# A change to a kernel

A Trainium2 kernel in Tile for eight cores. Each change is traced through the code before it is run; then its result is given, and at the end why.

## The inputs

From the reference program:

~~~python
kernel_name = 'mk_xattn_ffn_d1_seqx_r4_24dd10'
~~~

The reference program's inputs, by name, type and shape, before any split over the cores:

~~~text
x: bfloat16 [4, 512, 512]
ctx_512: bfloat16 [4, 512, 128]
L0_ffn_gate_w: bfloat16 [8, 512]
L0_ffn_w1: bfloat16 [8, 512, 352]
L0_ffn_w2: bfloat16 [8, 352, 512]
L0_ffn_w3: bfloat16 [8, 512, 352]
L0_ffn_sw1: bfloat16 [512, 352]
L0_ffn_sw2: bfloat16 [352, 512]
L0_ffn_sw3: bfloat16 [512, 352]
~~~

## The kernel

This version passes the check below.

~~~python
import concourse.bass as bass
import concourse.tile as tile
from concourse import mybir
from concourse.libnrt import PhysicalAddress, get_dma_mask_from_physical, logical_to_physical_core_id
BF = mybir.dt.bfloat16
F32 = mybir.dt.float32
I32 = mybir.dt.int32
U32 = mybir.dt.uint32
ACT = mybir.ActivationFunctionType
OP = mybir.AluOpType
PE, ACTE, DVE, POOL, SP = (mybir.EngineType.PE, mybir.EngineType.Activation, mybir.EngineType.DVE,
                           mybir.EngineType.Pool, mybir.EngineType.SP)
NB = 2
NG = 8
GJ = 4
D = 16
E = 512
T = 512
H = 352
NE = 8
NCH = 22
SCH = 3
def input_shard_spec():
    return {
        "x": (("core_a", "core_b"), "hbm", None),
        "ctx_512": (("core_a", "core_b"), None, None),
    }
def kernel(tc: tile.TileContext, ins: dict, outs: list) -> None:
    nc = tc.nc
    x, ctx = ins["x"], ins["ctx_512"]
    gate_w = ins["L0_ffn_gate_w"]
    w1, w3, w2 = ins["L0_ffn_w1"], ins["L0_ffn_w3"], ins["L0_ffn_w2"]
    sw1, sw3, sw2 = ins["L0_ffn_sw1"], ins["L0_ffn_sw3"], ins["L0_ffn_sw2"]
    out = outs[0]
    with (
        tc.sbuf_pool(name="const", bufs=1) as cp,
        tc.sbuf_pool(name="work", bufs=2) as wp,
        tc.sbuf_pool(name="pexp", bufs=3) as pp,
        tc.psum_pool(name="ps_s", bufs=2) as ps_s,
        tc.psum_pool(name="ps_m", bufs=1) as ps_m,
        tc.psum_pool(name="ps_h", bufs=2) as ps_h,
    ):
        x_sb = cp.tile([128, NB, E], BF, name="x_sb")
        c_sb = cp.tile([128, 4, 128], BF, name="c_sb")
        g_sb = cp.tile([8, E], BF, name="g_sb")
        xr = x[0].rearrange("(b p) e -> b p e", p=128)
        nc.sync.dma_start(out=x_sb[:, 0, :], in_=xr[0])
        nc.scalar.dma_start(out=c_sb[:], in_=ctx[0].rearrange("(c p) e -> p c e", p=128))
        nc.sync.dma_start(out=x_sb[:, 1, :], in_=xr[1])
        nc.sync.dma_start(out=g_sb[:], in_=gate_w[:, :])
        w1s = cp.tile([128, 4, NE * H + H], BF, name="w1s")
        w3s = cp.tile([128, 4, NE * H + H], BF, name="w3s")
        w2s = cp.tile([128, NCH + SCH, E], BF, name="w2s")
        w2f = w2.rearrange("e h d -> (e h) d").rearrange("(c p) d -> p c d", p=128)
        nc.sync.dma_start(out=w1s[:, :, NE * H:], in_=sw1.rearrange("(p c) h -> p c h", c=4))
        nc.sync.dma_start(out=w3s[:, :, NE * H:], in_=sw3.rearrange("(p c) h -> p c h", c=4))
        nc.sync.dma_start(out=w2s[:, NCH:NCH + 2, :], in_=sw2[0:256].rearrange("(c p) d -> p c d", p=128))
        nc.sync.dma_start(out=w2s[0:96, NCH + 2, :], in_=sw2[256:352])
        for e in range(NE):
            nc.sync.dma_start(out=w1s[:, :, e * H:(e + 1) * H], in_=w1[e].rearrange("(p c) h -> p c h", c=4))
            nc.sync.dma_start(out=w3s[:, :, e * H:(e + 1) * H], in_=w3[e].rearrange("(p c) h -> p c h", c=4))
            if e % 2 == 0:
                lo, hi = (e // 2) * 6, min((e // 2) * 6 + 6, NCH)
                nc.sync.dma_start(out=w2s[:, lo:hi, :], in_=w2f[:, lo:hi, :])
        ident = cp.tile([128, 128], BF, name="ident")
        nc.gpsimd.memset(ident[:], 1.0)
        nc.gpsimd.affine_select(out=ident[:], in_=ident[:], compare_op=OP.is_equal, fill=0.0,
                                base=0, pattern=[[-1, 128]], channel_multiplier=1)
        iota8 = cp.tile([128, 8], F32, name="iota8")
        nc.gpsimd.iota(iota8[:], pattern=[[1, 8]], base=0, channel_multiplier=0,
                       allow_small_or_imprecise_dtypes=True)
        kx = cp.tile([128, 4, NG, 32], BF, name="kx")
        nc.gpsimd.memset(kx[:, :, :, 16:32], 0.0)
        nc.gpsimd.memset(kx[:, :, :, 16:17], 1.0)
        nc.scalar.copy(kx[:, :, :, 0:16], c_sb[:].rearrange("p c (g d) -> p c g d", d=16))
        xq = cp.tile([128, NB, 2, 4, 4, 32], BF, name="xq")
        for b in range(NB):
            for G in range(2):
                nc.gpsimd.memset(xq[:, b, G, :, :, 16:32], 0.0)
        esel = cp.tile([128, NE, H], BF, name="esel")
        nc.gpsimd.memset(esel[:], 1.0)
        nc.gpsimd.affine_select(out=esel[:], in_=esel[:], compare_op=OP.is_equal, fill=0.0,
                                base=0, pattern=[[-1, NE], [0, H]], channel_multiplier=1)
        cpad = cp.tile([128, NB, 128], BF, name="cpad")
        nc.gpsimd.memset(cpad[:], 0.0)
        def rstd_of(var, tag):
            v = wp.tile([128, 1], F32, tag=tag + "v")
            vh = wp.tile([128, 1], F32, tag=tag + "vh")
            yi = wp.tile([128, 1], I32, tag=tag + "yi")
            a = wp.tile([128, 1], F32, tag=tag + "a")
            ys = [wp.tile([128, 1], F32, tag=tag + f"y{i}", name=f"{tag}y{i}") for i in range(3)]
            nc.vector.tensor_scalar(v[:], var, 1e-5, None, OP.add)
            nc.vector.tensor_scalar(vh[:], v[:], 0.5, None, OP.mult)
            nc.vector.tensor_scalar(yi[:], v[:].bitcast(I32), 1, None, OP.arith_shift_right)
            nc.vector.tensor_scalar(ys[0][:].bitcast(I32), yi[:], -1.0, float(0x5F3759DF), OP.mult, OP.add)
            y = ys[0]
            for i in (1, 2):
                nc.vector.tensor_scalar(a[:], y[:], y[:], vh[:], OP.mult, OP.mult)
                nc.vector.tensor_scalar(ys[i][:], a[:], 1.5, y[:], OP.subtract, OP.mult)
                y = ys[i]
            return y
        def layernorm(src, dsts, tag):
            st = wp.tile([128, 6], F32, tag=tag + "st")
            mv = wp.tile([128, 2], F32, tag=tag + "mv")
            nc.vector.bn_stats(st[:], src)
            nc.vector.bn_aggr(mv[:], st[:])
            r = rstd_of(mv[:, 1:2], tag)
            for dst, part in dsts:
                nc.vector.tensor_scalar(dst, part, mv[:, 0:1], r[:], OP.subtract, OP.mult)
        kT = cp.tile([128, 2, T], BF, name="kT")
        qT = cp.tile([128, NB, 2, 4, 128], BF, name="qT")
        ones = cp.tile([128, 1], BF, name="ones")
        nc.gpsimd.memset(ones[:], 1.0)
        def k_transposes():
            tp = ps_h.tile([128, 2, T], BF, tag="h", name="tpk")
            for G in range(2):
                for c in range(4):
                    nc.tensor.transpose(tp[:, G, c * 128:(c + 1) * 128], kx[:, c, G * 4:G * 4 + 4, :], ident[:])
            nc.scalar.copy(kT[:], tp[:])
        def q_norm(b):
            xv = x_sb[:, b, :].rearrange("p (G r i d) -> p G i r d", G=2, r=4, i=4)
            layernorm(x_sb[:, b, :], [(xq[:, b, G, :, :, 0:16], xv[:, G]) for G in range(2)], "n")
        def q_transposes(b, split):
            tp = ps_h.tile([128, 2, 4, 128], BF, tag="h", name="tpq")
            for G in range(2):
                for i in range(4):
                    nc.tensor.transpose(tp[:, G, i, :], xq[:, b, G, i].rearrange("p r d -> p (r d)"), ident[:])
            nc.vector.tensor_copy(qT[:, b], tp[:])
        K2_LIMIT = 182.0
        flag = cp.tile([1, 1], I32, name="flag")
        def guard_flag():
            sq = wp.tile([128, 32, 16], F32, tag="sq", bufs=1)
            k2 = wp.tile([128, 32], F32, tag="k2", bufs=1)
            km = wp.tile([128, 1], F32, tag="km", bufs=1)
            fl = wp.tile([128, 1], BF, tag="fl", bufs=1)
            nc.scalar.activation(sq[:], c_sb[:].rearrange("p c (g d) -> p (c g) d", d=16), ACT.Square)
            nc.vector.tensor_reduce(k2[:], sq[:], axis=mybir.AxisListType.X, op=OP.add)
            nc.vector.tensor_reduce(km[:], k2[:], axis=mybir.AxisListType.X, op=OP.max)
            nc.vector.tensor_scalar(fl[:], km[:], K2_LIMIT, None, OP.is_le)
            fp = ps_h.tile([1, 1], F32, tag="h", name="fp")
            nc.tensor.matmul(fp[:], lhsT=fl[:], rhs=ones[:], start=True, stop=True)
            nc.vector.tensor_copy(flag[:], fp[:])
            return nc.values_load(flag[0:1, 0:1], engines=[PE, DVE], min_val=0, max_val=128)
        def guard(b, safe_rows):
            with tc.If(safe_rows < 128):
                mx = wp.tile([128, 2, 4, 4], F32, tag="mx", bufs=1)
                for half in range(2):
                    for i in range(4):
                        for p in range(2):
                            s_ps = ps_s.tile([128, 2, T], F32, tag="s", name="g_ps")
                            for rr in range(2):
                                r0 = 32 * (2 * p + rr)
                                nc.tensor.matmul(s_ps[:, rr, :], lhsT=qT[r0:r0 + 32, b, half, i, :],
                                                 rhs=kT[r0:r0 + 32, half, :], start=True, stop=True)
                            nc.vector.tensor_reduce(mx[:, half, i, 2 * p:2 * p + 2], s_ps[:],
                                                    axis=mybir.AxisListType.X, op=OP.max)
                nc.vector.tensor_scalar(xq[:, b, :, :, :, 16], mx[:], -1.0, None, OP.mult)
                q_transposes(b, False)
        y1 = cp.tile([128, NB, E], F32, name="y1")
        tiles = [(b, half, i, p) for b in range(NB) for half in range(2) for i in range(4) for p in range(2)]
        s_of, p_of, o_of = {}, {}, {}
        def qk(j):
            b, half, i, p = tiles[j]
            s_of[j] = s_ps = ps_s.tile([128, 2, 4, 128], F32, tag="s", name="s_ps")
            for c in range(4):
                for rr in range(2):
                    r0 = 32 * (2 * p + rr)
                    nc.tensor.matmul(s_ps[:, rr, c, :],
                                     lhsT=kT[r0:r0 + 32, half, c * 128:(c + 1) * 128],
                                     rhs=qT[r0:r0 + 32, b, half, i, :],
                                     start=True, stop=True)
        def expo(j):
            p_of[j] = pe = pp.tile([128, 2, 4, 128], BF, tag="p", name="pe")
            nc.scalar.activation(pe[:], s_of.pop(j)[:], ACT.Exp, scale=0.25)
        def pv(j):
            b, half, i, p = tiles[j]
            if (i, p) == (0, 0):
                o_of[0] = ps_m.tile([128, 16, 17], F32, tag="o", name="o_ps")
            o_ps, pe = o_of[0], p_of.pop(j)
            for rr in range(2):
                for c in range(4):
                    nc.tensor.matmul(o_ps[:, (2 * p + rr) * 4 + i, :], lhsT=pe[:, rr, c, :],
                                     rhs=kx[:, c, half * 4 + 2 * p + rr, 0:17], start=(c == 0), stop=(c == 3))
            if (i, p) == (3, 1):
                r = wp.tile([128, 16], F32, tag="r")
                at = wp.tile([128, 16, D], F32, tag="at")
                nc.vector.reciprocal(r[:], o_ps[:, :, 16])
                nc.vector.tensor_tensor(at[:], o_ps[:, :, 0:16], r[:].unsqueeze(2).to_broadcast([128, 16, D]), OP.mult)
                sl = slice(half * 256, half * 256 + 256)
                nc.vector.tensor_tensor(y1[:, b, sl], at[:].rearrange("p h d -> p (h d)"), x_sb[:, b, sl], OP.add)
        gT = cp.tile([128, 4, 8], BF, name="gT")
        def gate_setup():
            tp = ps_h.tile([128, 4, 8], BF, tag="h", name="tpg")
            gr = g_sb[:].rearrange("e (p c) -> e c p", c=4)
            for c in range(4):
                nc.tensor.transpose(tp[:, c, :], gr[:, c, :], ident[0:8, 0:8])
            nc.vector.tensor_copy(gT[:], tp[:])
        x2T = cp.tile([128, NB, 4, 128], BF, name="x2T")
        cT = cp.tile([128, NB, 128], BF, name="cT")
        def route(b):
            xn2 = wp.tile([128, E], BF, tag="xn2")
            layernorm(y1[:, b, :], [(xn2[:], y1[:, b, :])], "m")
            yield
            xr2 = xn2[:].rearrange("p (d c) -> p c d", c=4)
            tp = ps_h.tile([128, 4, 128], BF, tag="h", name="tpx")
            for c in range(4):
                nc.tensor.transpose(tp[:, c, :], xr2[:, c, :], ident[:])
            nc.vector.tensor_copy(x2T[:, b], tp[:])
            yield
            lg = ps_h.tile([128, 8], F32, tag="h", name="lg")
            for c in range(4):
                nc.tensor.matmul(lg[:], lhsT=x2T[:, b, c, :], rhs=gT[:, c, :], start=(c == 0), stop=(c == 3))
            th = wp.tile([128, 8], F32, tag="th")
            s = wp.tile([128, 8], F32, tag="sg")
            m8 = wp.tile([128, 8], F32, tag="m8")
            i8 = wp.tile([128, 8], U32, tag="i8")
            idf = wp.tile([128, 2], F32, tag="idf")
            den = wp.tile([128, 1], F32, tag="den")
            rc = wp.tile([128, 1], F32, tag="rc")
            wk = wp.tile([128, 2], F32, tag="wk")
            e1 = wp.tile([128, 8], F32, tag="e1")
            e2 = wp.tile([128, 8], F32, tag="e2")
            nc.scalar.activation(th[:], lg[:], ACT.Tanh, scale=0.5)
            nc.vector.tensor_scalar(s[:], th[:], 0.5, 0.5, OP.mult, OP.add)
            nc.vector.max(m8[:], s[:])
            nc.vector.max_index(i8[:], m8[:], s[:])
            nc.vector.tensor_copy(idf[:], i8[:, 0:2])
            nc.vector.tensor_scalar(den[:], m8[:, 0:1], m8[:, 1:2], 1e-20, OP.add, OP.add)
            nc.vector.reciprocal(rc[:], den[:])
            nc.vector.tensor_scalar(wk[:], m8[:, 0:2], rc[:], 1.25, OP.mult, OP.mult)
            nc.vector.tensor_scalar(e1[:], iota8[:], idf[:, 0:1], wk[:, 0:1], OP.is_equal, OP.mult)
            nc.vector.tensor_scalar(e2[:], iota8[:], idf[:, 1:2], wk[:, 1:2], OP.is_equal, OP.mult)
            nc.vector.tensor_add(cpad[:, b, 0:8], e1[:], e2[:])
            yield
            tc_ps = ps_h.tile([128, 128], BF, tag="h", name="tc_ps")
            nc.tensor.transpose(tc_ps[:], cpad[:, b, :], ident[:])
            nc.vector.tensor_copy(cT[:, b], tc_ps[:])
        ob = cp.tile([128, NB, E], BF, name="ob")
        order = [NCH, NCH + 1, NCH + 2] + list(range(NCH))
        ef = esel[:].rearrange("p e h -> p (e h)")
        def ffn(b):
            y_ps = ps_m.tile([128, E], F32, tag="y", name="y_ps")
            hps, acts = {}, {}
            def up(n):
                ch = order[n]
                rows = 96 if ch == NCH + 2 else 128
                hs = slice(ch * 128, ch * 128 + rows)
                hps[n] = hp = ps_h.tile([128, 3, 128], F32, tag="h", name="hp")
                for i, w in enumerate((w1s, w3s)):
                    for c in range(4):
                        nc.tensor.matmul(hp[0:rows, i, :], lhsT=w[:, c, hs], rhs=x2T[:, b, c, :],
                                         start=(c == 0), stop=(c == 3))
                if ch < NCH:
                    nc.tensor.matmul(hp[:, 2, :], lhsT=ef[:, hs], rhs=cT[:, b, :], start=True, stop=True)
            def act(n):
                ch, hp = order[n], hps.pop(n)
                rows = 96 if ch == NCH + 2 else 128
                t = wp.tile([128, 128], F32, tag="t", bufs=3, name="t")
                m1 = wp.tile([128, 128], F32, tag="m1", bufs=3, name="m1")
                acts[n] = a = wp.tile([128, 128], BF, tag="a", bufs=4, name="a")
                nc.scalar.activation(t[0:rows], hp[0:rows, 0, :], ACT.Tanh, scale=0.5)
                nc.vector.scalar_tensor_tensor(m1[0:rows], t[0:rows], 1.0, hp[0:rows, 0, :], OP.add, OP.mult)
                if ch < NCH:
                    m2 = wp.tile([128, 128], F32, tag="m2", bufs=3, name="m2")
                    nc.vector.tensor_tensor(m2[:], m1[:], hp[:, 1, :], OP.mult)
                    nc.vector.tensor_tensor(a[:], m2[:], hp[:, 2, :], OP.mult)
                else:
                    nc.vector.scalar_tensor_tensor(a[0:rows], m1[0:rows], 0.5, hp[0:rows, 1, :], OP.mult, OP.mult)
            def down(n):
                ch, a = order[n], acts.pop(n)
                rows = 96 if ch == NCH + 2 else 128
                nc.tensor.matmul(y_ps[:], lhsT=a[0:rows], rhs=w2s[0:rows, ch, :],
                                 start=(n == 0), stop=(n == len(order) - 1))
            for n in range(len(order) + 2):
                if 0 <= n - 1 < len(order):
                    act(n - 1)
                if n < len(order):
                    up(n)
                if n >= 2:
                    down(n - 2)
                yield
            nc.vector.tensor_add(ob[:, b, :], y_ps[:], y1[:, b, :])
        every = cp.tile([128, 7, NB, E], BF, name="every")
        of = out[:, :, :].flatten_outer_dims().rearrange("(r b p) e -> b p r e", b=NB, p=128)
        def route_to_zero(arm):
            first = arm.logical - arm.logical % 8
            phys = [logical_to_physical_core_id(first + r, arm.node_id_4, trn_type="TRN2") for r in range(8)]
            return arm.logical % 8, [get_dma_mask_from_physical(p, phys[0]) for p in phys], phys[0]
        def send(cc, b):
            for arm in tc.SwitchCoreId([POOL, SP], n=512):
                rank, masks, zero = route_to_zero(arm)
                if rank:
                    pa = PhysicalAddress.from_phys(zero)
                    cc.remote_dma(every[:, rank - 1, b, :], ob[:, b, :], remote_sem=cc.sems[b],
                                  pid=pa.pnc, routing_id=pa.rid, dma_engine_mask=masks[rank])
                else:
                    nc.sync.dma_start(out=of[b, :, 0], in_=ob[:, b, :])
                    cc.wait_inc(cc.sems[b], sum(bin(m).count("1") for m in masks[1:]), acquire=[every[:, :, b, :]])
                    nc.sync.dma_start(out=of[b, :, 1:8], in_=every[:, :, b, :])
        def run(gen, n=10 ** 6):
            for _ in range(n):
                if next(gen, 0) == 0:
                    return
        with (
            tc.manual_schedule(engines={PE, ACTE, DVE}),
            tc.collective(replica_groups=[list(range(8))], shared_outs=[every[:]], sems=NB) as cc,
        ):
            warm = wp.tile([128, 1], F32, tag="warm", bufs=1)
            nc.scalar.activation(warm[:], ones[:], ACT.Exp)
            k_transposes()
            q_norm(0)
            q_transposes(0, True)
            safe_rows = guard_flag()
            guard(0, safe_rows)
            q_norm(1)
            q_transposes(1, True)
            gate_setup()
            guard(1, safe_rows)
            fill = {}
            r0, f0 = route(0), ffn(0)
            for j in (16, 19, 21, 24):
                fill[j] = lambda: run(r0, 1)
            for j in range(25, 32):
                fill[j] = lambda: run(f0, 1)
            qk(0)
            for j in range(32):
                expo(j)
                if j + 1 < 32:
                    qk(j + 1)
                if j:
                    pv(j - 1)
                if j in fill:
                    fill[j]()
            pv(31)
            r1, f1 = route(1), ffn(1)
            for _ in range(4):
                run(r1, 1)
                run(f0, 4)
            run(f0)
            cc.wait_entry_barrier(synchronizes=[every[:]])
            send(cc, 0)
            run(f1)
            send(cc, 1)
~~~

## The check

Each version is built for the chip and then run in the instruction-level simulator with its race detector on. The run must end, and the outputs must be finite and agree with the reference within bounds. A version can fail by a data race, a semaphore race, a deadlock, NaN or inf, wrong values, a read of memory that it has not written, or a refusal by the build. The simulator fills memory that was never written with NaN and refuses most reads of bytes that still belong to an earlier tile. Tile gives a tile its slot at its first write; tiles of one tag take their slots in the order in which the code first writes them, while other ready work may be reordered; a deadlock over slots is found when the kernel is built.

## Change 1, to the kernel above

~~~diff
--- before.py
+++ after.py
@@ -12,14 +12,14 @@
                            mybir.EngineType.Pool, mybir.EngineType.SP)
 NB = 2
 NG = 8
-GJ = 4
 D = 16
 E = 512
 T = 512
 H = 352
+HP = 384
 NE = 8
-NCH = 22
-SCH = 3
+CAP = 64
+NOV = 3
 def input_shard_spec():
     return {
         "x": (("core_a", "core_b"), "hbm", None),
@@ -48,41 +48,43 @@
         nc.scalar.dma_start(out=c_sb[:], in_=ctx[0].rearrange("(c p) e -> p c e", p=128))
         nc.sync.dma_start(out=x_sb[:, 1, :], in_=xr[1])
         nc.sync.dma_start(out=g_sb[:], in_=gate_w[:, :])
-        w1s = cp.tile([128, 4, NE * H + H], BF, name="w1s")
-        w3s = cp.tile([128, 4, NE * H + H], BF, name="w3s")
-        w2s = cp.tile([128, NCH + SCH, E], BF, name="w2s")
-        w2f = w2.rearrange("e h d -> (e h) d").rearrange("(c p) d -> p c d", p=128)
-        nc.sync.dma_start(out=w1s[:, :, NE * H:], in_=sw1.rearrange("(p c) h -> p c h", c=4))
-        nc.sync.dma_start(out=w3s[:, :, NE * H:], in_=sw3.rearrange("(p c) h -> p c h", c=4))
-        nc.sync.dma_start(out=w2s[:, NCH:NCH + 2, :], in_=sw2[0:256].rearrange("(c p) d -> p c d", p=128))
-        nc.sync.dma_start(out=w2s[0:96, NCH + 2, :], in_=sw2[256:352])
-        for e in range(NE):
-            nc.sync.dma_start(out=w1s[:, :, e * H:(e + 1) * H], in_=w1[e].rearrange("(p c) h -> p c h", c=4))
-            nc.sync.dma_start(out=w3s[:, :, e * H:(e + 1) * H], in_=w3[e].rearrange("(p c) h -> p c h", c=4))
-            if e % 2 == 0:
-                lo, hi = (e // 2) * 6, min((e // 2) * 6 + 6, NCH)
-                nc.sync.dma_start(out=w2s[:, lo:hi, :], in_=w2f[:, lo:hi, :])
+        w1s = cp.tile([128, 4, (NE + 1) * HP], BF, name="w1s")
+        w3s = cp.tile([128, 4, (NE + 1) * HP], BF, name="w3s")
+        w2s = cp.tile([128, NE + 1, 3, E], BF, name="w2s")
+        for e in (NE, *range(NE)):
+            a1, a3, a2 = (sw1, sw3, sw2) if e == NE else (w1[e], w3[e], w2[e])
+            nc.sync.dma_start(out=w1s[:, :, e * HP:e * HP + H], in_=a1.rearrange("(p c) h -> p c h", c=4))
+            nc.sync.dma_start(out=w3s[:, :, e * HP:e * HP + H], in_=a3.rearrange("(p c) h -> p c h", c=4))
+            nc.sync.dma_start(out=w2s[:, e, 0:2, :], in_=a2[0:256].rearrange("(c p) d -> p c d", p=128))
+            nc.sync.dma_start(out=w2s[0:96, e, 2, :], in_=a2[256:352])
+        ones = cp.tile([128, 128], BF, name="ones")
+        nc.gpsimd.memset(ones[:], 1.0)
         ident = cp.tile([128, 128], BF, name="ident")
-        nc.gpsimd.memset(ident[:], 1.0)
-        nc.gpsimd.affine_select(out=ident[:], in_=ident[:], compare_op=OP.is_equal, fill=0.0,
+        nc.gpsimd.affine_select(out=ident[:], in_=ones[:], compare_op=OP.is_equal, fill=0.0,
                                 base=0, pattern=[[-1, 128]], channel_multiplier=1)
-        iota8 = cp.tile([128, 8], F32, name="iota8")
-        nc.gpsimd.iota(iota8[:], pattern=[[1, 8]], base=0, channel_multiplier=0,
-                       allow_small_or_imprecise_dtypes=True)
         kx = cp.tile([128, 4, NG, 32], BF, name="kx")
         nc.gpsimd.memset(kx[:, :, :, 16:32], 0.0)
         nc.gpsimd.memset(kx[:, :, :, 16:17], 1.0)
-        nc.scalar.copy(kx[:, :, :, 0:16], c_sb[:].rearrange("p c (g d) -> p c g d", d=16))
+        nc.vector.tensor_copy(kx[:, :, :, 0:16], c_sb[:].rearrange("p c (g d) -> p c g d", d=16))
         xq = cp.tile([128, NB, 2, 4, 4, 32], BF, name="xq")
-        for b in range(NB):
+        for G in range(2):
+            nc.gpsimd.memset(xq[:, 0, G, :, :, 16:32], 0.0)
+        def late_constants():
             for G in range(2):
-                nc.gpsimd.memset(xq[:, b, G, :, :, 16:32], 0.0)
-        esel = cp.tile([128, NE, H], BF, name="esel")
-        nc.gpsimd.memset(esel[:], 1.0)
-        nc.gpsimd.affine_select(out=esel[:], in_=esel[:], compare_op=OP.is_equal, fill=0.0,
-                                base=0, pattern=[[-1, NE], [0, H]], channel_multiplier=1)
-        cpad = cp.tile([128, NB, 128], BF, name="cpad")
-        nc.gpsimd.memset(cpad[:], 0.0)
+                nc.gpsimd.memset(xq[:, 1, G, :, :, 16:32], 0.0)
+            nc.gpsimd.iota(iota8[:], pattern=[[1, 8]], base=0, channel_multiplier=0,
+                           allow_small_or_imprecise_dtypes=True)
+            nc.gpsimd.iota(slots[:], pattern=[[1, CAP]], base=1, channel_multiplier=0,
+                           allow_small_or_imprecise_dtypes=True)
+            nc.gpsimd.affine_select(out=tri[:], in_=ones[:], compare_op=OP.is_ge, fill=0.0,
+                                    base=0, pattern=[[1, 128]], channel_multiplier=-1)
+            nc.gpsimd.memset(ovp[:], 0.0)
+            for w in (w1s, w3s):
+                nc.gpsimd.memset(w[:].rearrange("p c (e h) -> p c e h", h=HP)[:, :, :, H:HP], 0.0)
+        iota8 = cp.tile([128, 8], F32, name="iota8")
+        slots = cp.tile([128, CAP], BF, name="slots")
+        tri = cp.tile([128, 128], BF, name="tri")
+        ovp = cp.tile([128, NB, 4, 16], F32, name="ovp")
         def rstd_of(var, tag):
             v = wp.tile([128, 1], F32, tag=tag + "v")
             vh = wp.tile([128, 1], F32, tag=tag + "vh")
@@ -90,8 +92,8 @@
             a = wp.tile([128, 1], F32, tag=tag + "a")
             ys = [wp.tile([128, 1], F32, tag=tag + f"y{i}", name=f"{tag}y{i}") for i in range(3)]
             nc.vector.tensor_scalar(v[:], var, 1e-5, None, OP.add)
+            nc.vector.tensor_scalar(yi[:], v[:].bitcast(I32), 1, None, OP.arith_shift_right)
             nc.vector.tensor_scalar(vh[:], v[:], 0.5, None, OP.mult)
-            nc.vector.tensor_scalar(yi[:], v[:].bitcast(I32), 1, None, OP.arith_shift_right)
             nc.vector.tensor_scalar(ys[0][:].bitcast(I32), yi[:], -1.0, float(0x5F3759DF), OP.mult, OP.add)
             y = ys[0]
             for i in (1, 2):
@@ -109,40 +111,48 @@
                 nc.vector.tensor_scalar(dst, part, mv[:, 0:1], r[:], OP.subtract, OP.mult)
         kT = cp.tile([128, 2, T], BF, name="kT")
         qT = cp.tile([128, NB, 2, 4, 128], BF, name="qT")
-        ones = cp.tile([128, 1], BF, name="ones")
-        nc.gpsimd.memset(ones[:], 1.0)
         def k_transposes():
-            tp = ps_h.tile([128, 2, T], BF, tag="h", name="tpk")
             for G in range(2):
+                tp = ps_h.tile([128, T], BF, tag="h", name="tpk")
                 for c in range(4):
-                    nc.tensor.transpose(tp[:, G, c * 128:(c + 1) * 128], kx[:, c, G * 4:G * 4 + 4, :], ident[:])
-            nc.scalar.copy(kT[:], tp[:])
+                    nc.tensor.transpose(tp[:, c * 128:(c + 1) * 128], kx[:, c, G * 4:G * 4 + 4, :], ident[:])
+                nc.scalar.copy(kT[:, G], tp[:])
         def q_norm(b):
             xv = x_sb[:, b, :].rearrange("p (G r i d) -> p G i r d", G=2, r=4, i=4)
             layernorm(x_sb[:, b, :], [(xq[:, b, G, :, :, 0:16], xv[:, G]) for G in range(2)], "n")
         def q_transposes(b, split):
-            tp = ps_h.tile([128, 2, 4, 128], BF, tag="h", name="tpq")
             for G in range(2):
+                tp = ps_h.tile([128, 4, 128], BF, tag="h", name="tpq")
                 for i in range(4):
-                    nc.tensor.transpose(tp[:, G, i, :], xq[:, b, G, i].rearrange("p r d -> p (r d)"), ident[:])
-            nc.vector.tensor_copy(qT[:, b], tp[:])
+                    nc.tensor.transpose(tp[:, i, :], xq[:, b, G, i].rearrange("p r d -> p (r d)"), ident[:])
+                (nc.scalar.copy if split and G else nc.vector.tensor_copy)(qT[:, b, G], tp[:])
         K2_LIMIT = 182.0
         flag = cp.tile([1, 1], I32, name="flag")
+        safe = []
         def guard_flag():
             sq = wp.tile([128, 32, 16], F32, tag="sq", bufs=1)
-            k2 = wp.tile([128, 32], F32, tag="k2", bufs=1)
-            km = wp.tile([128, 1], F32, tag="km", bufs=1)
+            mt = wp.tile([128, 32], F32, tag="mt", bufs=1)
             fl = wp.tile([128, 1], BF, tag="fl", bufs=1)
-            nc.scalar.activation(sq[:], c_sb[:].rearrange("p c (g d) -> p (c g) d", d=16), ACT.Square)
-            nc.vector.tensor_reduce(k2[:], sq[:], axis=mybir.AxisListType.X, op=OP.add)
-            nc.vector.tensor_reduce(km[:], k2[:], axis=mybir.AxisListType.X, op=OP.max)
-            nc.vector.tensor_scalar(fl[:], km[:], K2_LIMIT, None, OP.is_le)
+            cv = c_sb[:].rearrange("p c (g d) -> p (c g) d", d=16)
+            nc.gpsimd.tensor_tensor(sq[:], cv, cv, OP.mult)
+            w = 8
+            while w > 1:
+                nc.gpsimd.tensor_tensor(sq[:, :, 0:w], sq[:, :, 0:w], sq[:, :, w:2 * w], OP.add)
+                w //= 2
+            nc.gpsimd.tensor_tensor(mt[:], sq[:, :, 0], sq[:, :, 1], OP.add)
+            w = 16
+            while w:
+                nc.gpsimd.tensor_tensor(mt[:, 0:w], mt[:, 0:w], mt[:, w:2 * w], OP.max)
+                w //= 2
+            nc.gpsimd.tensor_scalar(fl[:], mt[:, 0:1], K2_LIMIT, None, OP.is_le)
+            yield
             fp = ps_h.tile([1, 1], F32, tag="h", name="fp")
-            nc.tensor.matmul(fp[:], lhsT=fl[:], rhs=ones[:], start=True, stop=True)
+            nc.tensor.matmul(fp[:], lhsT=fl[:], rhs=ones[:, 0:1], start=True, stop=True)
             nc.vector.tensor_copy(flag[:], fp[:])
-            return nc.values_load(flag[0:1, 0:1], engines=[PE, DVE], min_val=0, max_val=128)
-        def guard(b, safe_rows):
-            with tc.If(safe_rows < 128):
+            safe.append(nc.values_load(flag[0:1, 0:1], engines=[PE, DVE], min_val=0, max_val=128,
+                                       skip_runtime_bounds_check_because="it counts rows among 128"))
+        def guard(b):
+            with tc.If(safe[0] < 128):
                 mx = wp.tile([128, 2, 4, 4], F32, tag="mx", bufs=1)
                 for half in range(2):
                     for i in range(4):
@@ -175,8 +185,8 @@
         def pv(j):
             b, half, i, p = tiles[j]
             if (i, p) == (0, 0):
-                o_of[0] = ps_m.tile([128, 16, 17], F32, tag="o", name="o_ps")
-            o_ps, pe = o_of[0], p_of.pop(j)
+                o_of[0] = ps_m.tile([128, 512], F32, tag="o", name="o_ps")
+            o_ps, pe = o_of[0][:, 0:272].rearrange("p (h d) -> p h d", d=17), p_of.pop(j)
             for rr in range(2):
                 for c in range(4):
                     nc.tensor.matmul(o_ps[:, (2 * p + rr) * 4 + i, :], lhsT=pe[:, rr, c, :],
@@ -195,21 +205,46 @@
             for c in range(4):
                 nc.tensor.transpose(tp[:, c, :], gr[:, c, :], ident[0:8, 0:8])
             nc.vector.tensor_copy(gT[:], tp[:])
-        x2T = cp.tile([128, NB, 4, 128], BF, name="x2T")
-        cT = cp.tile([128, NB, 128], BF, name="cT")
-        def route(b):
+        ob = cp.tile([128, NB, E], BF, name="ob")
+        def block(b):
+            n_alloc = [0, 0]
+            def bank(shape, dt, name):
+                n_alloc[0] += 1
+                if b and n_alloc[0] % 2:
+                    big = ps_s.tile([128, 2, 4, 128], F32, tag="s", name=name)
+                    flat = big[:, 0].rearrange("p c q -> p (c q)")
+                    if dt == BF:
+                        flat = flat.bitcast(BF)
+                else:
+                    flat = ps_h.tile([128, 512 if dt == F32 else 1024], dt, tag="h", name=name)[:]
+                n = 1
+                for s in shape:
+                    n *= s
+                flat = flat[:, 0:n]
+                if len(shape) == 2:
+                    return flat.rearrange("p (a b) -> p a b", b=shape[1])
+                if len(shape) == 3:
+                    return flat.rearrange("p (a b c) -> p a b c", b=shape[1], c=shape[2])
+                return flat
+            def ybank(name):
+                n_alloc[1] += 1
+                return ps_m.tile([128, E], F32, tag="o" if b and n_alloc[1] % 2 else "y", name=name)
+            evac = nc.scalar.copy if b else nc.vector.tensor_copy
             xn2 = wp.tile([128, E], BF, tag="xn2")
             layernorm(y1[:, b, :], [(xn2[:], y1[:, b, :])], "m")
-            yield
-            xr2 = xn2[:].rearrange("p (d c) -> p c d", c=4)
-            tp = ps_h.tile([128, 4, 128], BF, tag="h", name="tpx")
+            xs2 = xn2[:].rearrange("p (d c) -> p c d", c=4)
+            yield
+            yield
+            yield
+            x2T = wp.tile([128, 4, 128], BF, tag="x2T")
+            tp = bank([4, 128], BF, "tpx")
             for c in range(4):
-                nc.tensor.transpose(tp[:, c, :], xr2[:, c, :], ident[:])
-            nc.vector.tensor_copy(x2T[:, b], tp[:])
-            yield
-            lg = ps_h.tile([128, 8], F32, tag="h", name="lg")
+                nc.tensor.transpose(tp[:, c, :], xs2[:, c, :], ident[:])
+            evac(x2T[:], tp)
+            yield
+            lg = bank([8], F32, "lg")
             for c in range(4):
-                nc.tensor.matmul(lg[:], lhsT=x2T[:, b, c, :], rhs=gT[:, c, :], start=(c == 0), stop=(c == 3))
+                nc.tensor.matmul(lg, lhsT=x2T[:, c, :], rhs=gT[:, c, :], start=(c == 0), stop=(c == 3))
             th = wp.tile([128, 8], F32, tag="th")
             s = wp.tile([128, 8], F32, tag="sg")
             m8 = wp.tile([128, 8], F32, tag="m8")
@@ -218,68 +253,181 @@
             den = wp.tile([128, 1], F32, tag="den")
             rc = wp.tile([128, 1], F32, tag="rc")
             wk = wp.tile([128, 2], F32, tag="wk")
-            e1 = wp.tile([128, 8], F32, tag="e1")
             e2 = wp.tile([128, 8], F32, tag="e2")
-            nc.scalar.activation(th[:], lg[:], ACT.Tanh, scale=0.5)
+            em = wp.tile([128, 8], BF, tag="em")
+            c1 = wp.tile([128, 8], F32, tag="c1")
+            cw = wp.tile([128, 8], F32, tag="cw")
+            nc.scalar.activation(th[:], lg, ACT.Tanh, scale=0.5)
             nc.vector.tensor_scalar(s[:], th[:], 0.5, 0.5, OP.mult, OP.add)
             nc.vector.max(m8[:], s[:])
             nc.vector.max_index(i8[:], m8[:], s[:])
             nc.vector.tensor_copy(idf[:], i8[:, 0:2])
+            nc.vector.tensor_scalar(e2[:], iota8[:], idf[:, 1:2], None, OP.is_equal)
+            nc.vector.scalar_tensor_tensor(em[:], iota8[:], idf[:, 0:1], e2[:], OP.is_equal, OP.add)
             nc.vector.tensor_scalar(den[:], m8[:, 0:1], m8[:, 1:2], 1e-20, OP.add, OP.add)
             nc.vector.reciprocal(rc[:], den[:])
             nc.vector.tensor_scalar(wk[:], m8[:, 0:2], rc[:], 1.25, OP.mult, OP.mult)
-            nc.vector.tensor_scalar(e1[:], iota8[:], idf[:, 0:1], wk[:, 0:1], OP.is_equal, OP.mult)
-            nc.vector.tensor_scalar(e2[:], iota8[:], idf[:, 1:2], wk[:, 1:2], OP.is_equal, OP.mult)
-            nc.vector.tensor_add(cpad[:, b, 0:8], e1[:], e2[:])
-            yield
-            tc_ps = ps_h.tile([128, 128], BF, tag="h", name="tc_ps")
-            nc.tensor.transpose(tc_ps[:], cpad[:, b, :], ident[:])
-            nc.vector.tensor_copy(cT[:, b], tc_ps[:])
-        ob = cp.tile([128, NB, E], BF, name="ob")
-        order = [NCH, NCH + 1, NCH + 2] + list(range(NCH))
-        ef = esel[:].rearrange("p e h -> p (e h)")
-        def ffn(b):
-            y_ps = ps_m.tile([128, E], F32, tag="y", name="y_ps")
-            hps, acts = {}, {}
-            def up(n):
-                ch = order[n]
-                rows = 96 if ch == NCH + 2 else 128
-                hs = slice(ch * 128, ch * 128 + rows)
-                hps[n] = hp = ps_h.tile([128, 3, 128], F32, tag="h", name="hp")
-                for i, w in enumerate((w1s, w3s)):
+            nc.vector.tensor_scalar(c1[:], e2[:], wk[:, 1:2], None, OP.mult)
+            nc.vector.tensor_scalar(cw[:], iota8[:], idf[:, 0:1], wk[:, 0:1], OP.is_equal, OP.mult)
+            nc.gpsimd.tensor_tensor(cw[:], cw[:], c1[:], OP.add)
+            hps = {}
+            def up(key, w, rhs, e, chunks=range(3)):
+                hp = bank([2, len(chunks), w], F32, "hp")
+                for i, ws in enumerate((w1s, w3s)):
+                    for k, hc in enumerate(chunks):
+                        for c in range(4):
+                            col = bass.ds(e * HP + hc * 128, 128) if not isinstance(e, int) else \
+                                slice(e * HP + hc * 128, e * HP + hc * 128 + 128)
+                            nc.tensor.matmul(hp[:, i, k, :], lhsT=ws[:, c, col], rhs=rhs(c),
+                                             start=(c == 0), stop=(c == 3))
+                hps[key] = hp
+            def act(key):
+                hp = hps.pop(key)
+                n, w = hp.shape[2], hp.shape[3]
+                t = wp.tile([128, 3, CAP], F32, tag="t", bufs=3, name="t")
+                m1 = wp.tile([128, 3, CAP], F32, tag="m1", bufs=3, name="m1")
+                a = wp.tile([128, 3, CAP], BF, tag="a", bufs=6, name="a")
+                t, m1, a = [v[:].rearrange("p k w -> p (k w)")[:, 0:n * w].rearrange("p (k w) -> p k w", w=w)
+                            for v in (t, m1, a)]
+                nc.scalar.activation(t, hp[:, 0], ACT.Tanh, scale=0.5)
+                nc.vector.scalar_tensor_tensor(m1, t, 1.0, hp[:, 0], OP.add, OP.mult)
+                nc.vector.tensor_tensor(a, m1, hp[:, 1], OP.mult)
+                return a
+            sh = []
+            up("s0", 128, lambda c: x2T[:, c, :], NE, [0])
+            yield
+            sh.append(act("s0"))
+            up("s1", 128, lambda c: x2T[:, c, :], NE, [1])
+            yield
+            pc = bank([2, 8], F32, "pc")
+            nc.tensor.matmul(pc[:, 0, :], lhsT=tri[:], rhs=em[:], start=True, stop=True)
+            nc.tensor.matmul(pc[:, 1, :], lhsT=ones[:], rhs=em[:], start=True, stop=True)
+            q1 = wp.tile([128, 8], BF, tag="q1")
+            cnt = wp.tile([128, 8], F32, tag="cnt")
+            P = wp.tile([128, NE, CAP], BF, tag="P")
+            Pw = wp.tile([128, NE, CAP], BF, tag="Pw")
+            nc.vector.tensor_tensor(q1[:], pc[:, 0, :], em[:], OP.mult)
+            for hf in range(2):
+                sl = slice(4 * hf, 4 * hf + 4)
+                nc.vector.tensor_tensor(P[:, sl], q1[:, sl].unsqueeze(2).to_broadcast([128, 4, CAP]),
+                                        slots[:].unsqueeze(1).to_broadcast([128, 4, CAP]), OP.is_equal)
+            nc.vector.tensor_copy(cnt[:], pc[:, 1, :])
+            nc.gpsimd.tensor_tensor(Pw[:], P[:], cw[:].unsqueeze(2).to_broadcast([128, NE, CAP]), OP.mult)
+            sh.append(act("s1"))
+            up("s2", 128, lambda c: x2T[:, c, :], NE, [2])
+            yield
+            ov = ovp[:, b]
+            acc = wp.tile([128, 3 * NOV + 1, 8], F32, tag="acc")
+            q2 = wp.tile([128, 8], F32, tag="q2")
+            oi = wp.tile([1, 4], I32, tag="oi")
+            nc.gpsimd.tensor_scalar(acc[:, 3 * NOV], cnt[:], float(CAP), None, OP.is_gt)
+            nc.gpsimd.tensor_copy(ov[:, 0, 9:16], acc[:, 3 * NOV, 0:7])
+            for k, d in enumerate((1, 2, 4)):
+                nc.gpsimd.tensor_tensor(ov[:, k + 1, 8:16], ov[:, k, 8:16], ov[:, k, 8 - d:16 - d], OP.add)
+            nc.gpsimd.tensor_scalar(q2[:], q1[:], float(CAP), 0.0, OP.subtract, OP.max)
+            for k in range(NOV):
+                sel = wp.tile([128, 8], F32, tag=f"sel{k}")
+                nc.gpsimd.tensor_scalar(sel[:], ov[:, 3, 8:16], float(k), None, OP.is_equal)
+                nc.gpsimd.tensor_tensor(sel[:], sel[:], acc[:, 3 * NOV], OP.mult)
+                nc.gpsimd.tensor_tensor(acc[:, k], sel[:], q2[:], OP.mult)
+                nc.gpsimd.tensor_tensor(acc[:, NOV + k], sel[:], cw[:], OP.mult)
+                nc.gpsimd.tensor_tensor(acc[:, 2 * NOV + k], sel[:], iota8[:], OP.mult)
+            for w in (4, 2, 1):
+                nc.gpsimd.tensor_tensor(acc[:, :, 0:w], acc[:, :, 0:w], acc[:, :, w:2 * w], OP.add)
+            nc.gpsimd.tensor_copy(oi[:], acc[0:1, 2 * NOV:3 * NOV + 1, 0])
+            def gather(p):
+                gp = bank([4, 128], F32, "gp")
+                for c in range(4):
+                    nc.tensor.matmul(gp[:, c, :], lhsT=xs2[:, c, :],
+                                     rhs=P[:, 2 * p:2 * p + 2, :].rearrange("p e j -> p (e j)"),
+                                     start=True, stop=True)
+                xp = wp.tile([128, 4, 2, CAP], BF, tag="xp", bufs=3, name="xp")
+                evac(xp[:].rearrange("p c e j -> p c (e j)"), gp)
+                return xp
+            ysh = ybank("ysh")
+            def sdown(k):
+                rows = 96 if k == 2 else 128
+                nc.tensor.matmul(ysh[:], lhsT=sh[k][0:rows, 0, :], rhs=w2s[0:rows, NE, k, :],
+                                 start=(k == 0), stop=(k == 2))
+            xps = {0: gather(0)}
+            sdown(0)
+            sdown(1)
+            yield
+            sh.append(act("s2"))
+            xps[1] = gather(1)
+            yield
+            y2 = wp.tile([128, E], F32, tag="y2")
+            acts, ysb = {}, {}
+            wT = wp.tile([128, 4, 128], BF, tag="wT")
+            def down(p):
+                ys = ybank("ys")
+                for hc in range(3):
+                    rows = 96 if hc == 2 else 128
+                    for k in range(2):
+                        nc.tensor.matmul(ys[64 * k:64 * k + 64, :], lhsT=acts[2 * p + k][0:rows, hc, :],
+                                         rhs=w2s[0:rows, 2 * p + k, hc, :], start=(hc == 0), stop=(hc == 2))
+                ysb[p] = o = wp.tile([128, E], BF, tag="ysb", bufs=4, name="ysb")
+                evac(o[:], ys[:])
+            def wtrans():
+                tw = bank([4, 128], BF, "tw")
+                for p in range(4):
+                    nc.tensor.transpose(tw[:, p, :], Pw[:, 2 * p:2 * p + 2, :].rearrange("p e j -> p (e j)"), ident[:])
+                evac(wT[:], tw)
+            for p in range(4):
+                up(2 * p, CAP, lambda c: xps[p][:, c, 0, :], 2 * p)
+                if p == 0:
+                    sdown(2)
+                    nc.vector.scalar_tensor_tensor(y2[:], ysh[:], 0.5, y1[:, b, :], OP.mult, OP.add)
+                yield
+                acts[2 * p] = act(2 * p)
+                if 1 <= p < 3:
+                    xps[p + 1] = gather(p + 1)
+                up(2 * p + 1, CAP, lambda c: xps[p][:, c, 1, :], 2 * p + 1)
+                if p == 1:
+                    wtrans()
+                if p:
+                    down(p - 1)
+                yield
+                acts[2 * p + 1] = act(2 * p + 1)
+            yield
+            down(3)
+            vals = nc.values_load_multi_w_load_instructions(
+                oi[0:1, 0:4], engines=[PE, ACTE, DVE], min_val=0, max_val=7,
+                skip_runtime_bounds_check_because="sums of an expert index or of at most three ones")[1]
+            yield
+            for k in range(NOV):
+                with tc.If(vals[3] > k):
+                    sk, ck = acc[:, k, 0:1], acc[:, NOV + k, 0:1]
+                    Pk = wp.tile([128, CAP], BF, tag="Pk", name="Pk")
+                    Pwk = wp.tile([128, CAP], BF, tag="Pwk", name="Pwk")
+                    nc.vector.tensor_scalar(Pk[:], slots[:], sk, None, OP.is_equal)
+                    nc.vector.tensor_scalar(Pwk[:], slots[:], sk, ck, OP.is_equal, OP.mult)
+                    gp = bank([4, CAP], F32, "gpk")
                     for c in range(4):
-                        nc.tensor.matmul(hp[0:rows, i, :], lhsT=w[:, c, hs], rhs=x2T[:, b, c, :],
-                                         start=(c == 0), stop=(c == 3))
-                if ch < NCH:
-                    nc.tensor.matmul(hp[:, 2, :], lhsT=ef[:, hs], rhs=cT[:, b, :], start=True, stop=True)
-            def act(n):
-                ch, hp = order[n], hps.pop(n)
-                rows = 96 if ch == NCH + 2 else 128
-                t = wp.tile([128, 128], F32, tag="t", bufs=3, name="t")
-                m1 = wp.tile([128, 128], F32, tag="m1", bufs=3, name="m1")
-                acts[n] = a = wp.tile([128, 128], BF, tag="a", bufs=4, name="a")
-                nc.scalar.activation(t[0:rows], hp[0:rows, 0, :], ACT.Tanh, scale=0.5)
-                nc.vector.scalar_tensor_tensor(m1[0:rows], t[0:rows], 1.0, hp[0:rows, 0, :], OP.add, OP.mult)
-                if ch < NCH:
-                    m2 = wp.tile([128, 128], F32, tag="m2", bufs=3, name="m2")
-                    nc.vector.tensor_tensor(m2[:], m1[:], hp[:, 1, :], OP.mult)
-                    nc.vector.tensor_tensor(a[:], m2[:], hp[:, 2, :], OP.mult)
-                else:
-                    nc.vector.scalar_tensor_tensor(a[0:rows], m1[0:rows], 0.5, hp[0:rows, 1, :], OP.mult, OP.mult)
-            def down(n):
-                ch, a = order[n], acts.pop(n)
-                rows = 96 if ch == NCH + 2 else 128
-                nc.tensor.matmul(y_ps[:], lhsT=a[0:rows], rhs=w2s[0:rows, ch, :],
-                                 start=(n == 0), stop=(n == len(order) - 1))
-            for n in range(len(order) + 2):
-                if 0 <= n - 1 < len(order):
-                    act(n - 1)
-                if n < len(order):
-                    up(n)
-                if n >= 2:
-                    down(n - 2)
-                yield
-            nc.vector.tensor_add(ob[:, b, :], y_ps[:], y1[:, b, :])
+                        nc.tensor.matmul(gp[:, c, :], lhsT=xs2[:, c, :], rhs=Pk[:], start=True, stop=True)
+                    xk = wp.tile([128, 4, CAP], BF, tag="xk", name="xk")
+                    nc.vector.tensor_copy(xk[:], gp)
+                    tw = bank([128], BF, "twk")
+                    nc.tensor.transpose(tw[0:CAP], Pwk[:], ident[:])
+                    wk_T = wp.tile([CAP, 128], BF, tag="wkT", name="wkT")
+                    nc.scalar.copy(wk_T[:], tw[0:CAP])
+                    up("o", CAP, lambda c: xk[:, c, :], vals[k])
+                    a = act("o")
+                    ys = ybank("ysk")
+                    for hc in range(3):
+                        rows = 96 if hc == 2 else 128
+                        nc.tensor.matmul(ys[0:CAP, :], lhsT=a[0:rows, hc, :],
+                                         rhs=w2s[0:rows, bass.ds(vals[k], 1), hc, :].rearrange("p o d -> p (o d)"),
+                                         start=(hc == 0), stop=(hc == 2))
+                    yk = wp.tile([CAP, E], BF, tag="yk", name="yk")
+                    nc.scalar.copy(yk[:], ys[0:CAP, :])
+                    yo = ybank("yo")
+                    nc.tensor.matmul(yo[:], lhsT=wk_T[:], rhs=yk[:], start=True, stop=True)
+                    nc.vector.tensor_add(y2[:], yo[:], y2[:])
+            yf = ybank("yf")
+            for p in range(4):
+                nc.tensor.matmul(yf[:], lhsT=wT[:, p, :], rhs=ysb[p][:], start=(p == 0), stop=(p == 3))
+            nc.vector.tensor_add(ob[:, b, :], yf[:], y2[:])
         every = cp.tile([128, 7, NB, E], BF, name="every")
         of = out[:, :, :].flatten_outer_dims().rearrange("(r b p) e -> b p r e", b=NB, p=128)
         def route_to_zero(arm):
@@ -306,22 +454,21 @@
             tc.collective(replica_groups=[list(range(8))], shared_outs=[every[:]], sems=NB) as cc,
         ):
             warm = wp.tile([128, 1], F32, tag="warm", bufs=1)
-            nc.scalar.activation(warm[:], ones[:], ACT.Exp)
+            nc.scalar.activation(warm[:], ones[:, 0:1], ACT.Exp)
+            gf = guard_flag()
+            run(gf, 1)
+            late_constants()
             k_transposes()
             q_norm(0)
             q_transposes(0, True)
-            safe_rows = guard_flag()
-            guard(0, safe_rows)
-            q_norm(1)
-            q_transposes(1, True)
-            gate_setup()
-            guard(1, safe_rows)
-            fill = {}
-            r0, f0 = route(0), ffn(0)
-            for j in (16, 19, 21, 24):
-                fill[j] = lambda: run(r0, 1)
-            for j in range(25, 32):
-                fill[j] = lambda: run(f0, 1)
+            run(gf)
+            guard(0)
+            g0, g1 = block(0), block(1)
+            fill = {j: (lambda: run(g0, 1)) for j in range(17, 32)}
+            fill[1] = lambda: q_norm(1)
+            fill[5] = lambda: q_transposes(1, False)
+            fill[6] = gate_setup
+            fill[10] = lambda: guard(1)
             qk(0)
             for j in range(32):
                 expo(j)
@@ -332,12 +479,11 @@
                 if j in fill:
                     fill[j]()
             pv(31)
-            r1, f1 = route(1), ffn(1)
-            for _ in range(4):
-                run(r1, 1)
-                run(f0, 4)
-            run(f0)
+            for _ in range(5):
+                run(g1, 1)
+                run(g0, 1)
+            run(g0)
             cc.wait_entry_barrier(synchronizes=[every[:]])
             send(cc, 0)
-            run(f1)
+            run(g1)
             send(cc, 1)
~~~

### Trace

1. Hunks, in the diff's order.
 - Constants: `HP = 384`, `CAP = 64`, `NOV = 3`.
 - Weights: `w1s`/`w3s` padded to 9×384 columns, `w2s` to `[128, 9, 3, 512]`.
 - `ones` becomes `[128, 128]`; `late_constants` writes xq block 1, `iota8`, `slots`, `tri`, `ovp` and the weight pads.
 - `rstd_of` swaps two independent lines.
 - The k and q transposes use one tag-"h" tile per G.
 - `guard_flag` moves to GpSimd and becomes a generator.
 - `o_ps` becomes a full bank.
 - `route` and `ffn` become `block(b)`, which has `bank`, `ybank`, gathers, and runtime `If`s for overflow.
 - The driver gets a new fill table.

2. Are pad columns read before they are written? `up` reads `e * HP + hc * 128` for 128 columns. With hc=2 that is columns 256..383, of which the DMA fills only 256..351. `w[:].rearrange(...)[:, :, :, H:HP]` is set to 0.0 for all nine e. It is traced from `late_constants()`, before any `up`, and its bytes are disjoint from the DMA's. `w2s` chunk 2 holds 96 rows, and every reader uses `0:rows` with rows 96. Closed.

3. Are names used before they are written? `iota8`, `slots`, `tri` and `ovp` are created after the `def` but before the call in the driver. `ones` is set before `ident` selects from it. xq block 1 columns 16:32 are set before `fill[1]` normalises and `fill[5]` transposes.

4. Guard arithmetic. The sum fold runs w = 8, 4, 2, then adds columns 0 and 1, giving 16 terms. The max fold runs w = 16, 8, 4, 2, 1 over 32. All operands are SBUF, so GpSimd is legal. The flag goes through PE into `fp`, and DVE copies it out.

5. PSUM space. "s" is two tiles of two banks (4), "o" and "y" are 1 + 1, and "h" is 2. The total is 8 banks exactly. `bank` gives 2048 bytes in either dtype. Its largest use is 4×128 fp32 = 512 columns; `up` with w=64 uses 2×3×64 = 384.

6. Do interleaved groups clear each other's bits? In `up`, each (i, k) group runs c = 0..3 to its end before the next starts. Cleared bits keep their data, so finished columns survive. `down` does interleave k=0 and k=1 in one bank, but at partitions 0..63 and 64..127. The Trainium skill's PSUM page states that groups in different quadrants of a bank are independent. `ybank` gives `ysh` to `sdown`, whose third matmul comes later; no other "y" tile is allocated for that block in between. Closed.

7. Slots of "h" for block 0, by step. Step 6: `hp` s1 is live, `pc` is allocated and read at once by `q1` and `cnt`, then `act("s1")` frees s1 and s2 is allocated in the freed slot's place. Correction: step 6 ends after s1's `up`; `pc` belongs to step 7, with the same counts. Step 8: s2 is live plus `gp`, which is evacuated at once. Step 13: up3 is live plus `tw`, evacuated at once. At most two are live, and each allocation finds a slot whose last reader is already emitted.

8. Interleaving. Fills j = 17..31 advance g0 by 15 steps. `pv(15)` is emitted at j=16, so `y1[:, 0]` exists at j=17. After `pv(31)`, five rounds take g1 through steps 1..5 and g0 through 16..20, its end. g1 leaves its s0 `hp` in tag "s" (third allocation, odd), so g0's overflow still has "h" to itself once `lg` is read by the Tanh. g1's `ysh` takes "o" only after `pv(31)`'s reads.

9. Does `guard(1)` at j=10 jam "s"? `expo(10)` has released one tile, and tile 11 is live unread. `g_ps` tiles each use a free slot and are reduced at once. A strict rotation would wait for `expo(11)`, emitted later. Slots are drawn from a free pool, and `expo(11)`, though emitted later, is on ACT and does not wait for the `If`, so tile 11's slot can come free too. The `If` body uses only PE and DVE: `q_transposes(b, False)` never picks `nc.scalar.copy`. Those two engines hold the register.

10. SBUF slots. Tag "a" has 6: s0 and s1 die at step 8, s2 at 10, a0 and a1 at `down(0)` in 13; about four are live at most. "xp" has 3 and two are needed. "ysb" has 4, all live until `yf` of g0, which is emitted before g1's `down(0)`.

11. Dispatch. `tri[p, j]` is 1 for j ≥ p, so `pc[:, 0]` is an inclusive rank and `q1` is 0 or 1..128, exact in bf16. `slots` is 1..64, so 0 never matches. Each expert counts at most 128; the total is 256, so at most three exceed 64 and leftovers are at most 64. `NOV = 3` suffices.

12. Overflow table. `ov[:, 0, 9:16]` receives flags 0..6; shifts by 1, 2, 4 read zeros from `ovp`'s low half, giving the exclusive rank. `sel` picks rank k and multiplies by the flag. Rows 0..9 of `acc` are all written before the fold of 4, 2, 1. `oi` takes rows 6..9: three expert indices and the count. Empty ranks give index 0, in bounds. A largest index 7 reaches column 7×384+384 = 3072 of 3456.

13. Does scale survive? Experts compute (1+t)·h·h3 without the 0.5, and `cw` carries 1.25, as before. The shared expert gets its 0.5 in `y2`. `wT` rows are 64k+j, matching `ysb[p]`.

14. Operand rules. Each DVE op has at most one PSUM tensor, for instance `q1` (pc), `a` (hp), `y2` (ysh, then yo), `ob` (yf). GpSimd reads `cnt`, the SBUF copy, never `pc`. Pointer scalars `sk`, `ck` are both F32. The overflow body uses PE, ACT and DVE, which are the engines of the value load. GpSimd chains stay within a partition; `oi` takes partition 0.

15. SBUF growth: `w1s` and `w3s` gain 2304 bytes each and `w2s` 2048, while `esel`'s 5632 goes. The new work tiles are a few KiB in all, so no limit is near.

16. Weighing. No certain fault was found. The riskiest new access is the runtime-indexed weight read in the `If`, `bass.ds(e * HP + hc * 128, 128)`, bounded by `max_val=7`. The next is `guard(1)` inside the attention loop. Builder handling of these dynamic operands is not visible. The forecast is a pass.

Verdict before the run: it passes the check (chance of passing: 75 in 100).

### Result

The version was refused by the build.

~~~text
AssertionError: tensor_tensor on nc.gpsimd: max with in0 dt.float32, in1 dt.float32 and out dt.float32 has no Pool-engine datapath: with a floating-point out the Pool engine runs only pow, or add, subtract and mult on floating-point inputs (neuron-cc: NCC_IBIR766 "the Pool engine only supports pow/add/subtract/mult for float TensorTensor", or NCC_IXCG966 / NCC_IXCG083 when in0 is a 32- or 64-bit integer); use nc.vector.tensor_tensor
~~~

## Trying a fix

The message refuses a `tensor_tensor` with `max` on `nc.gpsimd`: with a floating-point out, Pool runs only pow, add, subtract and mult. Both inputs and the out are float32. The only such line is `nc.gpsimd.tensor_tensor(mt[:, 0:w], mt[:, 0:w], mt[:, w:2 * w], OP.max)`, which the change added when it moved `guard_flag` to GpSimd; `mt` is F32. The other GpSimd `tensor_tensor` lines use `mult` or `add`. The repair has to yield 1 exactly where all 32 sums are at most `K2_LIMIT`. Comparing each sum first gives ones and zeros, and their product is that flag. Folding with `mult` keeps the guard on GpSimd, whereas a reduction on VectorE would undo part of the move.

~~~diff
--- before.py
+++ after.py
@@ -141,9 +141,10 @@
                 w //= 2
             nc.gpsimd.tensor_tensor(mt[:], sq[:, :, 0], sq[:, :, 1], OP.add)
+            nc.gpsimd.tensor_scalar(mt[:], mt[:], K2_LIMIT, None, OP.is_le)
             w = 16
             while w:
-                nc.gpsimd.tensor_tensor(mt[:, 0:w], mt[:, 0:w], mt[:, w:2 * w], OP.max)
+                nc.gpsimd.tensor_tensor(mt[:, 0:w], mt[:, 0:w], mt[:, w:2 * w], OP.mult)
                 w //= 2
-            nc.gpsimd.tensor_scalar(fl[:], mt[:, 0:1], K2_LIMIT, None, OP.is_le)
+            nc.gpsimd.tensor_copy(fl[:], mt[:, 0:1])
             yield
             fp = ps_h.tile([1, 1], F32, tag="h", name="fp")
~~~

The fold now uses an operation that the message lists, and products of ones and zeros are exact, so `fl` keeps its value in bf16. No tile is added, and each fold reads and writes within a partition. The refused line may have hidden others: the GpSimd `tensor_scalar` lines with comparisons and with `OP.max` in `q2`, the runtime-indexed weights, and the `If` bodies were never reached. These weigh more than the patch itself. Chance of passing: 71 in 100.

The patched version passed the check.

The pass confirms that the build takes the fold with `OP.mult`, and that the hidden risks in the forecast did not show in this check; the patched version was not run on a chip. The patch cures the fault for the check: a product of 32 ones and zeros is 1 only where every sum is within `K2_LIMIT`. The guard stays on GpSimd, at the price of one more Pool instruction, the `tensor_copy` into `fl`.

## Why change 1 failed

The deciding rule is one of operation, dtype and engine together, and it comes from the build's own check on Pool `tensor_tensor`; memory has no part in it. Before the change the kernel took this maximum with `nc.vector.tensor_reduce`, so it never met the Pool rule. The passing run also shows that the rule does not reach `OP.max` in the Pool `tensor_scalar` that writes `q2`: that line was kept and built.

On a chip. The build refuses this version, so no program exists and nothing reaches a chip.

The trace in hindsight. Step 4 went wrong: it found the fold over w = 16, 8, 4, 2, 1 and closed with "All operands are SBUF, so GpSimd is legal". That tests memory only, and assumes that any ALU operation with legal operands runs on Pool. Step 14, on operand rules, repeated the gap: it counted PSUM inputs and pointer scalars but not operation, dtype and engine together.

The printed lines carry everything the rule needs: `nc.gpsimd.tensor_tensor`, `OP.max`, and `mt` declared F32. The rule itself is the builder's and had to be known. The code being replaced did this maximum on VectorE, so the move to Pool was new and deserved an operation check.

The counts recheck: `w1s` grows by 2304 bytes, `w2s` by 2048, and `block` runs in 20 steps. Step 15 undercounts the new work tiles, which it puts at a few KiB in all: `P`, `Pw`, `xp`, `y2`, `ysb`, `wT`, `x2T`, `xk`, `yk`, `wkT`, `Pk` and `Pwk` with their buffers take about 23 KiB per partition. Its conclusion holds, since the patched version was built with them. Step 16 inherited the gap: it ranked the runtime-indexed weights and `guard(1)` in the loop as the main risks and did not list the Pool max. The patched version keeps both of those as they were, and it passed.

To carry over. When a change moves elementwise work to GpSimd, check each call's ALU operation and dtypes as well as its memory: the build allows Pool `tensor_tensor` with a floating-point out only for pow, or for add, subtract and mult on floating-point inputs, so an F32 max is refused.
